# A change to a kernel

A Trainium2 kernel in raw Bass. Each change is traced through the code before it is run; then its result is given, and at the end why.

## The inputs

From the reference program:

~~~python
kernel_name = 'mk_adj_preln_d4_adj_r2_cf9ea5'
~~~

The reference program's inputs, by name, type and shape:

~~~text
x: float32 [8, 2048, 64]
adj: float32 [8, 2048, 2048]
L0_gnn_U: float32 [2048, 16]
L0_gnn_w_scale: float32 []
L1_gnn_W: float32 [64, 64]
L1_gnn_a: float32 [128, 1]
L2_gnn_W1: float32 [64, 64]
L2_gnn_b1: float32 [64]
L2_gnn_W2: float32 [64, 64]
L2_gnn_b2: float32 [64]
L2_gnn_W_ih: float32 [192, 64]
L2_gnn_b_ih: float32 [192]
L2_gnn_W_hh: float32 [192, 64]
L2_gnn_b_hh: float32 [192]
L3_gnn_gamma: float32 [64]
L3_gnn_beta: float32 [64]
L3_gnn_W: float32 [64, 64]
L3_gnn_b: float32 [64]
~~~

## The kernel

This version passes the check below. Parts that the changes do not touch are left out, as marked.

~~~python
from contextlib import ExitStack
import concourse.bass as bass
from concourse import mybir
ALU = mybir.AluOpType
ACT = mybir.ActivationFunctionType
AX = mybir.AxisListType.X
F32 = mybir.dt.float32
F16 = mybir.dt.float16
BF16 = mybir.dt.bfloat16
I32 = mybir.dt.int32
P = 128
CB = 4
MAT_SCALE = 1024.0
# ... lines 14 to 20 stand in the diff
RSQRT_STEPS = 11
LN_STEPS = 6 + RSQRT_STEPS
U_SCALE = 16.0
class Chain:
    def __init__(self, eng, sem, base):
        self.eng, self.sem, self.base, self.n = eng, sem, base, 0
    def do(self, ins):
        ins.then_inc(self.sem, 1)
        self.n += 1
    def settle(self, back=0):
        self.eng.wait_ge(self.sem, self.base + (self.n - back))
    def link(self, ins):
        self.do(ins)
        self.settle()
# ... lines 35 to 39 left out
        ch.link(eng.scalar_tensor_tensor(out=t, in0=y, scalar=-0.5, in1=y, op0=ALU.mult, op1=ALU.mult))
        ch.link(eng.tensor_tensor(t, t, x, ALU.mult))
        ch.link(eng.scalar_tensor_tensor(out=y, in0=t, scalar=1.5, in1=y, op0=ALU.add, op1=ALU.mult))
def gnn_kernel(nc, x, adj, U, w_scale, L1W, L1a, W1, b1, W2, b2, W_ih, b_ih, W_hh, b_hh,
               gamma, beta, L3W, L3b, out, xs, vs):
    B, N, C = x.shape
    R = U.shape[1]
    NB = N // P
    NQ = NB // CB
    D = C + 1
    UK = 3 * R
    chunks = [(n, k) for n in range(NB) for k in range(n // CB + 1)]
    NCH = len(chunks)
    first_chunk = [chunks.index((n, 0)) for n in range(NB)]
    off_diag = [min(CB, n - CB * k) for n, k in chunks]
    up_index = [sum(1 for c in off_diag[:i] if c > 0) for i in range(NCH)]
    NUP = sum(1 for c in off_diag if c > 0)
    TCH = NB * NQ
# ... lines 58 to 62 left out
    with ctx:
        def sb(name, shape, dt):
            return ctx.enter_context(nc.sbuf_tensor(name, shape, dt))
        def sem(name):
            return ctx.enter_context(nc.semaphore(name))
        mat = sb("mat", [P, NB, NB, 2, P], F16)
        rows = sb("rows", [P, 2, N], F32)
        cols = sb("cols", [P, 2, NB, P], F32)
        s1row = cols[:, 0, :, :].rearrange("p i c -> p (i c)")
        m1T = s1row
# ... lines 73 to 75 left out
        cat = sb("cat", [P, NB, 2 * C + 1], F32)
        h = cat[:, :, C:2 * C]
        h1 = cat[:, :, C:2 * C + 1]
        xt = sb("xt", [P, NB, C], F32)
        vec = sb("vec", [P, NB, 2 * D], F16)
        vec_d = sb("vec_d", [P, NB, 2 * D], F16)
        u_st = vec_d[:, :, :].rearrange("p i c -> p (i c)")[0:UK, 0:N]
        vout = vec_d[:, :, :].bitcast(F32)
        tmp = sb("tmp", [P, NB, D], F32)
        scr = sb("scr", [P, 6 * 512], F32)
        a_sum_b = scr[:, 0:1024].rearrange("p (s n) -> p s n", s=2)
# ... lines 87 to 93 stand in the diff
        t_w = scr[:, 1024:1280].rearrange("p (i c) -> p i c", i=CB)
        msum = scr[:, 1280:1280 + CB * D].rearrange("p (i c) -> p i c", i=CB)
        catT = scr[:, 1600:1600 + CB * P]
        yred = sb("yred", [P, 2, 8 * D], F32)
# ... lines 98 to 100 left out
        yq = sb("yq", [P, CB, C], F32)
        rsum = sb("rsum", [P, NB, NQ], F32)
# ... lines 103 to 109 stand in the diff
        ident16 = sb("ident16", [P, P], F16)
        zeros16 = sb("zeros16", [P, P], F16)
        ones16 = sb("ones16", [P, P], F16)
        onesf = sb("onesf", [P, P], F32)
        wa = sb("wa", [C, C + 2], F32)
        wa1 = sb("wa1", [C, P], F32)
        w1s = sb("w1s", [C, C], F32)
        w2s = sb("w2s", [C, C], F32)
        b1s = sb("b1s", [C, 1], F32)
        b2s = sb("b2s", [P, C], F32)
        wcat = sb("wcat", [P, 4 * C], F32)
        bias2 = sb("bias2", [C, 4 * C], F16)
        bn_sum = sb("bn_sum", [P, 2, C], F32)
        bn_part = yred[:, 1, 0:2 * C].rearrange("p (t c) -> p t c", t=2)
        bnv = sb("bnv", [C, 8], F32)
        gb = sb("gb", [C, 2], F32)
# ... lines 126 to 139 left out
        fin_v = [vec[:, :, :].bitcast(F32), vout]
        fin_x = [xt[:, :, :], tmp[:, :, 0:C]]
# ... lines 142 to 144 left out
        t_elu = scr[:, 2816:2816 + CB * C].rearrange("p (i c) -> p i c", c=C)
        tp = ctx.enter_context(nc.psum_tensor("tp", [P, 2, 512], F32))
        acc = [ctx.enter_context(nc.psum_tensor(f"acc{i}", [P, 3, 512], F32)) for i in range(2)]
        s_ps = acc[0][:, 0:2, :]
        y_ps = acc[0][:, 2, :]
        deg_ps = acc[1][:, 2, 0:NB]
        k_ps = [acc[1][:, i, :].bitcast(F16) for i in range(2)]
        wh_ps = acc[0][:, 0:2, :].rearrange("p a (i c) -> p (a i) c", c=C)
        s12_ps = acc[0][:, 2, 0:2 * NB].rearrange("p (i t) -> p i t", t=2)
        m_ps = acc[1][:, 1:3, :].rearrange("p a (i c) -> p (a i) c", c=C)
        gate_ps = [acc[i][:, 2, :].rearrange("p (i c) -> p i c", c=4 * C) for i in range(2)]
        w_in, set_pe, set_dve, set_pool = (sem(n) for n in ("w_in", "set_pe", "set_dve", "set_pool"))
        row_in = [sem(f"row_in{i}") for i in range(2)]
        col_in = [sem(f"col_in{i}") for i in range(2)]
        arow_in = [sem(f"arow_in{i}") for i in range(2)]
        x0_in, xr_in, x1_out, x1_in = (sem(n) for n in ("x0_in", "xr_in", "x1_out", "x1_in"))
        x3_out, v3_out = sem("x3_out"), sem("v3_out")
        w3_in, e_set = sem("w3_in"), sem("e_set")
        fin_in = [sem(f"fin_in{i}") for i in range(2)]
        fin_out = [sem(f"fin_out{i}") for i in range(2)]
        at_done, slog_done, sig_done, asum_done, kf_done, khi_done, klo_done, kup_t, kup_done = (
            sem(n) for n in ("at_done", "slog_done", "sig_done", "asum_done", "kf_done", "khi_done",
                             "klo_done", "kup_t", "kup_done"))
        deg_done, deg_read, dh_done, v0_hi, v0_done, y_done, y_read, x1_done = (
            sem(n) for n in ("deg_done", "deg_read", "dh_done", "v0_hi", "v0_done", "y_done", "y_read", "x1_done"))
        ln0_step, h0_ready, deg_step, y_step, v_step, f_step = (
            sem(n) for n in ("ln0_step", "h0_ready", "deg_step", "y_step", "v_step", "f_step"))
# ... lines 172 to 179 stand in the diff
            "msg_in", "msg_done", "cat_t", "cat_cp", "gate_mm", "rz_done", "pre_done", "n_done", "gru_done"))
        x3_ready, m3_in, v3_done = sem("x3_ready"), sem("m3_in"), sem("v3_done")
        f_mm, f_vt, f_vtcp, f_out, f_relu, f_y, f_add = (sem(n) for n in (
# ... lines 183 to 192 stand in the diff
            sp.dma_start(tmp[:, :, 0:R], U.rearrange("(i p) r -> p i r", p=P)).then_inc(w_in, 16)
            sp.dma_start(wsc[:, :], w_scale.partition_broadcast(P)).then_inc(w_in, 16)
# ... lines 195 to 210 left out
            def load_step(b, n, first):
                s = n % 2
                if not (first and n < 2):
                    back = first_chunk[n - 1] if n >= 2 else first_chunk[NB - 1] - NCH if n == 0 else 0
                    sp.wait_ge(asum_done, b * NCH + back)
# ... lines 216 to 220 left out
            def load_residual(b):
                sp.dma_start(xt[:, :, :], xv[b]).then_inc(xr_in, 16)
            def store_x1(b):
                sp.wait_ge(x1_done, b * NQ + NQ)
                sp.dma_start(xs[b], xt[:, :, :]).then_inc(x1_out, 16)
# ... lines 226 to 237 left out
            def load_row(b, i, first):
                s = i % 2
                if first and i < 2:
                    sp.wait_ge(asum_done, B * NCH)
                else:
                    sp.wait_ge(a2t_done, b * TCH + NQ * (i - 1))
                sp.dma_start(rows[:, s, :], adj_rows[b, i]).then_inc(arow_in[s], 16)
            def store_x3(b):
                sp.wait_ge(x3_ready, b + 1)
                sp.dma_start(xs[b], xt[:, :, :]).then_inc(x3_out, 16)
# ... lines 248 to 253 left out
            sp.dma_start(xt[:, :, :], xs[0]).then_inc(x1_in, 16)
            with sp.Fori(0, B - 1) as b:
# ... lines 256 to 259 left out
                sp.dma_start(xt[:, :, :], xs[b + 1]).then_inc(x1_in, 16)
# ... lines 261 to 267 left out
            sp.wait_ge(x3_out, B * 16)
            sp.wait_ge(v3_out, B * 16)
# ... lines 270 to 286 left out
            for s in range(2):
                sp.wait_ge(fin_out[s], 16 * (B // 2))
# ... lines 289 to 295 left out
        def _(pe):
# ... lines 297 to 305 left out
            for o in range(2):
                for i in range(NB):
                    ins = pe.transpose(acc[o][0:UK, i // 8, :].bitcast(F16)[:, (i % 8) * P:(i % 8 + 1) * P],
# ... lines 309 to 311 left out
            def k_step(b, n, late):
                for k in range(n // CB + 1):
# ... lines 314 to 319 left out
                    if not known(b, ck - 1):
                        pe.wait_ge(asum_done, b * NCH + (ck - 1))
                        pe.wait_ge(sig_done, b * NCH + (ck - 1))
                    for m in range(m0, m1):
                        src = cols[:, n % 2, m, :] if m < n else rows[:, n % 2, n * P:(n + 1) * P]
                        ins = pe.transpose(tp[:, ck % 2, (m - m0) * P:(m - m0 + 1) * P], src, ident[:, :])
                    ins.then_inc(at_done, 1)
# ... lines 327 to 333 stand in the diff
                off, u = off_diag[ck], up_index[ck]
                if off <= 0:
                    return
                pe.wait_ge(klo_done, b * NCH + (ck + 1))
# ... lines 338 to 344 left out
                for m in range(CB * k, CB * k + off):
                    for part in range(2):
                        pe.matmul(deg_ps[:, m:m + 1], mat[:, n, m, part, :], ones16[:, 0:1],
                                  start=False, stop=False, skip_group_check=True)
                        c = (m - CB * k) * 2 + part
                        ins = pe.transpose(k_ps[u % 2][:, c * P:(c + 1) * P], mat[:, n, m, part, :], ident16[:, :])
                ins.then_inc(kup_t, 1)
            def finish_k(b, late):
                while late:
# ... lines 354 to 372 stand in the diff
                k_step(0, n, late)
            finish_k(0, late)
            with pe.Fori(1, B) as b:
                for n in range(NB):
# ... lines 377 to 383 stand in the diff
                    if c >= 2:
                        pe.wait_ge(alo_done, b * TCH + (c - 1))
                    for j in range(CB):
# ... lines 387 to 400 stand in the diff
                pe.matmul(tp[:, c, 0:1], zeros16[:, :], ones16[:, 0:1], start=True, stop=True)
# ... lines 402 to 412 left out
            def layer1(b):
# ... lines 414 to 419 left out
                for c in range(NQ):
                    dst = acc[1][:, c, :] if c < 3 else tp[:, 0, :]
# ... lines 422 to 429 left out
                pe.wait_ge(b_ready, b + 1)
                for q in range(NQ):
                    a = acc[q % 2]
                    if q >= 2:
                        pe.wait_ge(acc_read, b * (3 * NQ) + (q - 1))
                    for bank in range(3):
                        pe.matmul(a[:, bank, 0:3 * 2 * D], zeros16[:, :],
                                  vec[:, 0:3, :].rearrange("p i c -> p (i c)"),
# ... lines 438 to 446 stand in the diff
                        ins.then_inc(g_used, 1)
                    pe.matmul(a[:, 2, 2 * 2 * D:3 * 2 * D], zeros16[:, :], vec[:, 0, :], start=False, stop=True,
                              skip_group_check=True).then_inc(acc_done, 1)
            def layer2(b):
                h_transposed(b, 2)
                for c in range(NQ):
                    dst = acc[0][0:C, c, :] if c < 3 else acc[1][0:C, 0, :]
# ... lines 454 to 460 left out
                for q in range(NQ):
# ... lines 462 to 477 stand in the diff
                for i in range(CB):
                    g = gate_ps[i // 2][:, i % 2, :]
                    pe.matmul(g, catT[:, i * P:(i + 1) * P], wcat[:, :], start=True, stop=False)
                    ins = pe.matmul(g, ones16[0:C, :], bias2[:, :], start=False, stop=True)
# ... lines 482 to 496 stand in the diff
                layer3(b, True)
            layer1(B - 1)
            layer2(B - 1)
            layer3(B - 1, False)
# ... lines 501 to 509 left out
            with pe.Fori(0, B // 2) as t:
                for s in range(2):
                    pe.wait_ge(fin_in[s], t * 32 + 32)
                    for q in range(NQ):
# ... lines 514 to 522 left out
                        for i in range(CB):
                            ins = pe.matmul(acc[c % 2][:, 0, i * C:(i + 1) * C], fin_vt[c % 2][0:D, i * P:(i + 1) * P],
# ... lines 525 to 528 left out
        def _(act):
            def k_sig(b, ck):
                w = (min(CB, chunks[ck][0] + 1 - CB * chunks[ck][1])) * P
                act.wait_ge(slog_done, b * NCH + (ck + 1))
                if not known(b, ck - 1):
                    act.wait_ge(kf_done, b * NCH + (ck - 1))
                act.activation(s_sig_b[:, ck % 2, 0:w], s_ps[:, ck % 2, 0:w], ACT.Sigmoid,
                               scale=1.0 / (U_SCALE * U_SCALE)).then_inc(sig_done, 1)
            def k_hi(b, ck):
                n, k = chunks[ck]
                m0, m1 = CB * k, min(CB * k + CB, n + 1)
                act.wait_ge(kf_done, b * NCH + (ck + 1))
                act.activation(mat[:, n, m0:m1, 0, :],
                               k_f32_b[:, ck % 2, 0:(m1 - m0) * P].rearrange("p (i c) -> p i c", c=P),
                               ACT.Copy).then_inc(khi_done, 1)
            def k_up(b, ck):
                n, k = chunks[ck]
                off, u = off_diag[ck], up_index[ck]
                if off <= 0:
                    return
                act.wait_ge(kup_t, b * NUP + (u + 1))
                act.activation(mat[:, CB * k:CB * k + off, n, :, :],
# ... lines 551 to 563 stand in the diff
            with act.Fori(1, B) as b:
                k_batch(b)
            def a_hi(b, c):
                i, k = c // NQ, c % NQ
                act.wait_ge(a2t_done, b * TCH + (c + 1))
                act.activation(mat[:, CB * k:CB * k + CB, i, 0, :],
                               tp[:, c % 2, :].rearrange("p (j c) -> p j c", c=P), ACT.Copy,
                               scale=MAT_SCALE).then_inc(ahi_done, 1)
            for c in range(TCH):
# ... lines 573 to 577 left out
            def layer1(b):
                h_copy(b, 1)
                for c in range(NQ):
                    act.wait_ge(s1_mm, b * NQ + (c + 1))
                    src = acc[1][:, c, :] if c < 3 else tp[:, 0, :]
                    act.activation(s1row[:, c * 512:(c + 1) * 512], src, ACT.Copy).then_inc(s1_cp, 1)
                act.wait_ge(coef_in, b + 1)
                act.activation(coef[:, :, :], coef[:, :, :], ACT.Exp).then_inc(coef_done, 1)
# ... lines 586 to 594 stand in the diff
                    act.wait_ge(m1_mm, b * NQ + (c + 1))
                    src = acc[0][0:C, c, :] if c < 3 else acc[1][0:C, 0, :]
                    act.activation(m1T[0:C, c * 512:(c + 1) * 512], src, ACT.Relu, bias=b1s[:, 0:1]).then_inc(m1_cp, 1)
                act.wait_ge(m_sum, b + 1)
                act.activation(vec[:, :, 0:C], tmp[:, :, 0:C], ACT.Relu, scale=VEC_SCALE).then_inc(v_hi, 1)
                def gate_copies(q):
                    act.wait_ge(cat_t, b * NQ + (q + 1))
                    if q >= 1:
                        act.wait_ge(gate_mm, b * NQ + q)
                    act.activation(catT, tp[:, q % 2, :], ACT.Copy).then_inc(cat_cp, 1)
                    act.wait_ge(gate_mm, b * NQ + (q + 1))
                    if q >= 1:
                        act.wait_ge(gru_done, b * NQ + q)
# ... lines 608 to 622 stand in the diff
                if follow:
                    for c in range(TCH):
                        a_hi(b + 1, c)
                    act.wait_ge(v3_out, b * 16 + 16)
            with act.Fori(0, B - 1) as b:
# ... lines 628 to 630 left out
            layer1(B - 1)
            layer2(B - 1)
            layer3(B - 1, False)
            with act.Fori(0, B // 2) as t:
                for c in range(2 * NQ):
# ... lines 636 to 640 left out
                    act.activation(fin_r[c % 2], acc[c % 2][:, 0, 0:CB * C], ACT.Relu, scale=0.99).then_inc(f_relu, 1)
        @block.gpsimd
        def _(pool):
# ... lines 644 to 655 left out
            with pool.Fori(0, B) as b:
                for ck, (n, k) in enumerate(chunks):
                    m0, m1 = CB * k, min(CB * k + CB, n + 1)
                    pool.wait_ge(khi_done, b * NCH + (ck + 1))
                    pool.tensor_tensor(mat[:, n, m0:m1, 1, :],
                                       k_f32_b[:, ck % 2, 0:(m1 - m0) * P].rearrange("p (i c) -> p i c", c=P),
# ... lines 662 to 670 stand in the diff
        @block.vector
        def _(dve):
# ... lines 673 to 692 left out
            ch.link(dve.tensor_tensor(u_nat[:, 0, :, 2 * R:3 * R], u16, u_nat[:, 0, :, 0:R], ALU.subtract))
            ch.do(dve.tensor_copy(u_nat[:, 0, :, R:2 * R], u_nat[:, 0, :, 0:R]))
            ch.do(dve.tensor_copy(u_nat[:, 1, :, 0:R], u_nat[:, 0, :, 0:R]))
            ch.do(dve.tensor_copy(u_nat[:, 1, :, R:2 * R], u_nat[:, 0, :, 2 * R:3 * R]))
            ch.do(dve.tensor_copy(u_nat[:, 1, :, 2 * R:3 * R], u_nat[:, 0, :, 0:R]))
            ch.do(dve.tensor_tensor(bsum[:, 0:2 * C], bih[:, 0:2 * C], bhh[:, 0:2 * C], ALU.add))
            ch.do(dve.tensor_copy(bsum[:, 2 * C:3 * C], bih[:, 2 * C:3 * C]))
            ch.link(dve.tensor_copy(bsum[:, 3 * C:4 * C], bhh[:, 2 * C:3 * C]))
            ch.link(dve.tensor_copy(bhi, bsum))
            ch.link(dve.tensor_tensor(blo, bsum, bhi, ALU.subtract))
            ch.do(dve.tensor_copy(bias2[0:1, :], bhi[0:1, :]))
            ch.do(dve.tensor_copy(bias2[32:33, :], blo[32:33, :]))
# ... lines 705 to 719 left out
            def k_sum(b, ck):
# ... lines 721 to 724 left out
                dve.wait_ge(at_done, b * NCH + (ck + 1))
                if not known(b, ck - 1):
                    dve.wait_ge(kf_done, b * NCH + (ck - 1))
                dve.tensor_tensor(a_sum_b[:, ck % 2, 0:w], rows[:, n % 2, CB * k * P:CB * k * P + w],
                                  tp[:, ck % 2, 0:w], ALU.add).then_inc(asum_done, 1)
            def k_mul(b, ck):
                n, k = chunks[ck]
                w = min(CB, n + 1 - CB * k) * P
                dve.wait_ge(sig_done, b * NCH + (ck + 1))
                dve.wait_ge(asum_done, b * NCH + (ck + 1))
                if not known(b, ck - 1):
                    dve.wait_ge(klo_done, b * NCH + (ck - 1))
# ... lines 737 to 739 left out
            def y_post(b, q):
                dve.wait_ge(y_done, b * NQ + (q + 1))
                if q == 0:
                    dve.wait_ge(xr_in, b * 16 + 16)
                dve.tensor_reduce(yq[:, :, :], y_ps.rearrange("p (i s c) -> p i c s", s=2, c=C), AX,
                                  ALU.add).then_inc(y_read, 1)
                dve.wait_ge(y_read, b * NQ + (q + 1))
                dve.tensor_tensor(yq[:, :, :], yq[:, :, :],
                                  dscale[:, CB * q:CB * q + CB].unsqueeze(2).to_broadcast([P, CB, C]),
                                  ALU.mult).then_inc(y_step, 1)
                dve.wait_ge(y_step, b * NQ + (q + 1))
                dve.tensor_tensor(xt[:, CB * q:CB * q + CB, :], xt[:, CB * q:CB * q + CB, :], yq[:, :, :],
                                  ALU.add).then_inc(x1_done, 1)
                dve.wait_ge(x1_done, b * NQ + (q + 1))
            def k_batch(b, last):
                for ck in range(NCH + 1):
                    n = chunks[ck][0] if ck < NCH else NB
                    if last is not None and n % CB == 0 and n > 0 and (n == NB or chunks[ck][1] == 0):
                        y_post(last, n // CB - 1)
                    if ck < NCH:
# ... lines 760 to 762 left out
                    if ck < NCH and chunks[ck][1] == 0:
# ... lines 764 to 768 left out
                ch = Chain(dve, deg_step, b * DEG_STEPS)
                dve.wait_ge(kf_done, b * NCH + NCH)
# ... lines 771 to 777 left out
                ch.do(dve.tensor_scalar(dscale, dinv, wsc[:, 0:1], UNSCALE, ALU.mult, ALU.mult))
# ... lines 779 to 781 left out
                dve.scalar_tensor_tensor(out=vec[:, :, C:2 * C], in0=tmp[:, :, 0:C], scalar=VEC_SCALE,
                                         in1=vec[:, :, 0:C], op0=ALU.mult, op1=ALU.subtract).then_inc(v0_done, 1)
                assert ch.n == DEG_STEPS, ch.n
            k_batch(0, None)
            with dve.Fori(1, B) as b:
                k_batch(b, b - 1)
            def a_lo(b, c):
                i, k = c // NQ, c % NQ
                dve.wait_ge(ahi_done, b * TCH + (c + 1))
                dve.scalar_tensor_tensor(out=mat[:, CB * k:CB * k + CB, i, 1, :],
                                         in0=tp[:, c % 2, :].rearrange("p (j c) -> p j c", c=P), scalar=MAT_SCALE,
                                         in1=mat[:, CB * k:CB * k + CB, i, 0, :], op0=ALU.mult,
                                         op1=ALU.subtract).then_inc(alo_done, 1)
            for c in range(TCH):
                if c % (NQ * CB) == 0 and c > 0:
                    y_post(B - 1, c // (NQ * CB) - 1)
                a_lo(0, c)
            y_post(B - 1, NQ - 1)
            def wide(v, q=None):
                if q is None:
                    return v.unsqueeze(2).to_broadcast([P, NB, C])
                return v[:, CB * q:CB * q + CB].unsqueeze(2).to_broadcast([P, CB, C])
            def layer1(b, ch):
                dve.wait_ge(x1_in, b * 16 + 16)
                layer_norm(ch, xt[:, :, :], h_ready)
                s1, s2 = s12_ps[:, :, 0], s12_ps[:, :, 1]
                dve.wait_ge(wh_mm, b + 1)
                dve.tensor_reduce(small[:, 0:1], s2, AX, ALU.max).then_inc(mx_in, 1)
# ... lines 810 to 815 left out
                ch.link(dve.scalar_tensor_tensor(out=tn, in0=var, scalar=0.2, in1=var, op0=ALU.mult, op1=ALU.max))
                ch.do(dve.tensor_tensor(coef[:, 0, :], var, tn, ALU.subtract))
# ... lines 818 to 824 stand in the diff
                ch.link(dve.tensor_scalar(coef[:, 2:4, :], coef[:, 2:4, :], ATT_SCALE, None, ALU.mult))
                for t in range(2):
                    w = coef[:, 2 + t, :]
                    if t == 1:
                        ch.settle()
                    ch.do(dve.tensor_tensor(tmp[:, :, 0:C], wh_ps, wide(w), ALU.mult))
                    dve.tensor_copy(tmp[:, :, C:D], w.unsqueeze(2)).then_inc(bw_ready, 1)
                    dve.wait_ge(bw_hi, b * 2 + (t + 1))
                    v = (vec, vec_d)[t]
                    ins = dve.tensor_tensor(v[:, :, D:2 * D], tmp[:, :, :], v[:, :, 0:D], ALU.subtract)
                    if t == 0:
                        ch.do(ins)
# ... lines 837 to 856 stand in the diff
                    for bank in range(3):
                        k = min(3, 2 * CB - 3 * bank)
                        ins = dve.tensor_reduce(nsum[:, 3 * bank:3 * bank + k, :],
                                                a[:, bank, 0:k * 2 * D].rearrange("p (i s c) -> p i c s", s=2, c=D),
                                                AX, ALU.add)
                    ins.then_inc(acc_read, 1)
                    dve.wait_ge(acc_read, b * (3 * NQ) + (q + 1))
                    for t in range(2):
                        ch.do(dve.tensor_tensor(nwt[:, CB * t:CB * t + CB, :], nsum[:, CB * t:CB * t + CB, :],
                                                coef[:, t, CB * q:CB * q + CB].unsqueeze(2).to_broadcast([P, CB, D]),
                                                ALU.mult))
                    ch.settle()
                    ch.link(dve.tensor_tensor(nsum[:, 0:CB, :], nwt[:, 0:CB, :], nwt[:, CB:2 * CB, :], ALU.add))
                    den = tn[:, 0:CB]
                    ch.link(dve.reciprocal(den.unsqueeze(2), nsum[:, 0:CB, C:D]))
                    ch.link(dve.tensor_tensor(yq[:, :, :], nsum[:, 0:CB, 0:C],
                                              den.unsqueeze(2).to_broadcast([P, CB, C]), ALU.mult))
                    dve.tensor_scalar(t_elu, yq[:, :, :], 0.0, None, ALU.min).then_inc(elu_in, 1)
                    return q
                def post_end(q):
                    dve.wait_ge(elu_exp, b * NQ + (q + 1))
                    ch.link(dve.scalar_tensor_tensor(out=yq[:, :, :], in0=yq[:, :, :], scalar=0.0, in1=t_elu,
                                                     op0=ALU.max, op1=ALU.add))
# ... lines 880 to 893 stand in the diff
            def layer2(b, ch):
                layer_norm(ch, xt[:, :, :], h_ready)
# ... lines 896 to 898 left out
                ch.do(dve.memset(vec[:, :, C:D], VEC_SCALE))
                ch.do(dve.memset(vec[:, :, 2 * D - 1:2 * D], 0.0))
                dve.wait_ge(v_hi, b * 2 + 1)
                ch.link(dve.tensor_scalar(tmp[:, :, 0:C], tmp[:, :, 0:C], 0.0, VEC_SCALE, ALU.max, ALU.mult))
                dve.tensor_tensor(vec[:, :, D:D + C], tmp[:, :, 0:C], vec[:, :, 0:C], ALU.subtract).then_inc(v_ready, 1)
                def message(q):
                    dve.wait_ge(acc_done, b * (3 * NQ) + NQ + (q + 1))
                    if q >= 1:
                        dve.wait_ge(msg_done, b * NQ + q)
                    for k in range(2):
                        ins = dve.tensor_reduce(msum[:, 2 * k:2 * k + 2, :],
                                                acc[q % 2][:, k, 0:4 * D].rearrange("p (i s c) -> p i c s", s=2, c=D),
                                                AX, ALU.add)
                    ins.then_inc(acc_read, 1)
                    dve.wait_ge(acc_read, b * (3 * NQ) + NQ + (q + 1))
# ... lines 914 to 920 stand in the diff
                        ch.do(dve.scalar_tensor_tensor(out=t_w[:, s, :], in0=t_rz[:, s, 0:C], scalar=1.0,
                                                       in1=gate_ps[k][:, :, 3 * C:4 * C], op0=ALU.add, op1=ALU.mult))
                    ch.settle()
                    for k in range(2):
                        s = slice(2 * k, 2 * k + 2)
# ... lines 926 to 931 stand in the diff
                                                     op0=ALU.add, op1=ALU.mult))
# ... lines 933 to 942 stand in the diff
                dve.wait_ge(x3_ready, b + 1)
                rsqrt(ch, dve, dinv, deg, tn)
                ch.do(dve.tensor_tensor(tmp[:, :, 0:C], h, wide(dinv), ALU.mult))
# ... lines 946 to 949 left out
                dve.scalar_tensor_tensor(out=vec[:, :, D:2 * D], in0=tmp[:, :, :], scalar=VEC_SCALE,
                                         in1=vec[:, :, 0:D], op0=ALU.mult, op1=ALU.subtract).then_inc(v_ready, 1)
                dve.wait_ge(v_ready, b * 2 + 2)
                ch.link(dve.tensor_tensor(tmp[:, :, 0:C], h, h, ALU.mult))
                ch.do(dve.tensor_reduce(bn_part[:, 0, :], h.rearrange("p i c -> p c i"), AX, ALU.add))
                ch.link(dve.tensor_reduce(bn_part[:, 1, :], tmp[:, :, 0:C].rearrange("p i c -> p c i"), AX, ALU.add))
                ch.link(dve.tensor_tensor(bn_sum[:, :, :], bn_sum[:, :, :], bn_part[:, :, :], ALU.add))
                def post(q):
                    ch.settle()
                    dve.wait_ge(acc_done, b * (3 * NQ) + 2 * NQ + (q + 1))
                    for k in range(2):
                        ins = dve.tensor_reduce(msum[:, 2 * k:2 * k + 2, :],
                                                acc[q % 2][:, k, 0:4 * D].rearrange("p (i s c) -> p i c s", s=2, c=D),
                                                AX, ALU.add)
                    ins.then_inc(acc_read, 1)
                    dve.wait_ge(acc_read, b * (3 * NQ) + 2 * NQ + (q + 1))
                    ch.link(dve.tensor_tensor(msum, msum, sqd[:, CB * q:CB * q + CB].unsqueeze(2)
                                              .to_broadcast([P, CB, D]), ALU.mult))
                    ins = dve.tensor_tensor(vout[:, CB * q:CB * q + CB, :], msum, h1[:, CB * q:CB * q + CB, :], ALU.add)
                    if q == NQ - 1:
                        ins.then_inc(v3_done, 1)
                    else:
                        ch.do(ins)
                if follow:
                    for c in range(TCH):
                        a_lo(b + 1, c)
                        if c % (NQ * CB) == 3 and c > 3:
                            post(c // (NQ * CB) - 1)
                    post(NQ - 1)
                else:
                    for q in range(NQ):
                        post(q)
            def layers(b, follow):
                ch = Chain(dve, v_step, b * V_STEPS)
                layer1(b, ch)
                layer2(b, ch)
                layer3(b, ch, follow)
                assert ch.n == V_STEPS, ch.n
            with dve.Fori(0, B - 1) as b:
                layers(b, True)
            layers(B - 1, False)
# ... lines 991 to 995 left out
            ch.link(dve.tensor_scalar(bnv[:, 0:2], tp[0:C, 0, 0:2], 1.0 / (B * N), None, ALU.mult))
            ch.link(dve.tensor_tensor(vr, mu, mu, ALU.mult))
            ch.link(dve.tensor_tensor(vr, ex2, vr, ALU.subtract))
# ... lines 999 to 1002 left out
            ch.link(dve.tensor_tensor(sh, gb[:, 1:2], t1, ALU.subtract))
            ch.do(dve.tensor_scalar(fold[:, 0:C], ident[0:C, 0:C], sc, None, ALU.mult))
# ... lines 1005 to 1009 left out
            with dve.Fori(0, B // 2) as t:
                for s in range(2):
                    dve.wait_ge(fin_in[s], t * 32 + 32)
                    for q in range(NQ):
                        c = s * NQ + q
                        dve.wait_ge(f_relu, t * (2 * NQ) + (c + 1))
                        dve.scalar_tensor_tensor(out=fin_y[c % 2], in0=acc[c % 2][:, 0, 0:CB * C], scalar=0.01,
                                                 in1=fin_r[c % 2], op0=ALU.mult, op1=ALU.add).then_inc(f_y, 1)
                        dve.wait_ge(f_y, t * (2 * NQ) + (c + 1))
                        xq = fin_x[s][:, CB * q:CB * q + CB, :]
# ... lines 1020 to 1042 left out
~~~

## The check

Each version is built for the chip and then run in the instruction-level simulator with its race detector on. The run must end, and the outputs must be finite and agree with the reference within bounds. A version can fail by a data race, a semaphore race, a deadlock, NaN or inf, wrong values, a read of memory that it has not written, or a refusal by the build. The simulator fills memory that was never written with NaN and refuses most reads of bytes that still belong to an earlier tile. The race detector takes semaphore waits and drains, with what follows from them, as order. Queue order serves between TensorE's matmuls and transposes, except in the row-tile case below; on another engine it does not order a compute instruction's write after an earlier compute instruction's read, whatever the distance. It also counts as data races, when nothing orders them, two engines on one PSUM bank and 32-partition quadrant, reads included; two matmuls from different row tiles of one tiling mode into one bank and quadrant; and two Pool instructions in which different Q7 cores both read or both write the same 16 partitions, the cores being counted from each operand's start partition. A wait on an engine's compute instruction covers its earlier compute instructions. Most reads of SBUF or PSUM bytes last written under another tensor's name are refused, padding included.

## Change 1, to the kernel above

~~~diff
--- before.py
+++ after.py
@@ -14,7 +14,9 @@
 VEC_SCALE = 64.0
 UNSCALE = 1.0 / (MAT_SCALE * VEC_SCALE)
 ATT_SCALE = 1024.0
-RING = 3
+RING = 5
+LATE = 4
+STEEP = float(2 ** 40)
 LN_EPS = 1e-5
 BN_EPS = 1e-5
 DEG_EPS = 1e-12
@@ -87,7 +89,7 @@
         s_sig_b = scr[:, 1024:2048].rearrange("p (s n) -> p s n", s=2)
         k_f32_b = scr[:, 2048:3072].rearrange("p (s n) -> p s n", s=2)
         half = scr[:, :].bitcast(F16).rearrange("p (s n) -> p s n", n=512)
-        pos_b, mask_b, g1_b, g2_b = (half[:, a:z, :] for a, z in ((0, 2), (2, 5), (5, 8), (8, 11)))
+        pos_b, neg_b = half[:, 0:RING, :], half[:, RING:2 * RING, :]
         t_rz = scr[:, 0:512].rearrange("p (i c) -> p i c", i=CB)
         t_pre = scr[:, 512:768].rearrange("p (i c) -> p i c", i=CB)
         t_n = scr[:, 768:1024].rearrange("p (i c) -> p i c", i=CB)
@@ -103,7 +105,7 @@
         st = sb("st", [P, 8, NB], F32)
         mean, var, rstd, tn, dscale, deg, dinv, sqd = (st[:, i, :] for i in range(8))
         coef = sb("coef", [P, 4, NB], F32)
-        s2neg = sb("s2neg", [P, NB], F32)
+        s2st = sb("s2st", [P, NB], F32)
         small = sb("small", [P, 4], F32)
         wsc = sb("wsc", [P, 1], F32)
         ident = sb("ident", [P, P], F32)
@@ -172,8 +174,9 @@
         a2t_done, ahi_done, alo_done = (sem(n) for n in ("a2t_done", "ahi_done", "alo_done"))
         h_ready, ht_t, ht_cp, wh_mm, s1_mm, s1_cp, mx_in, mx_t, mx_r, mx_b = (sem(n) for n in (
             "h_ready", "ht_t", "ht_cp", "wh_mm", "s1_mm", "s1_cp", "mx_in", "mx_t", "mx_r", "mx_b"))
-        coef_in, coef_done, bw_ready, bw_hi, b_ready, g1_done, g2_done, g_used = (sem(n) for n in (
-            "coef_in", "coef_done", "bw_ready", "bw_hi", "b_ready", "g1_done", "g2_done", "g_used"))
+        nb_done = sem("nb_done")
+        coef_in, coef_done, bw_ready, bw_hi, b_ready, g1_done, g2_pool, g2_dve, pos_done, g_used = (sem(n) for n in (
+            "coef_in", "coef_done", "bw_ready", "bw_hi", "b_ready", "g1_done", "g2_pool", "g2_dve", "pos_done", "g_used"))
         acc_done, acc_read, elu_in, elu_exp, m1_mm, m1_cp, m_mm, m_sum, v_hi, v_ready = (sem(n) for n in (
             "acc_done", "acc_read", "elu_in", "elu_exp", "m1_mm", "m1_cp", "m_mm", "m_sum", "v_hi", "v_ready"))
         msg_in, msg_done, cat_t, cat_cp, gate_mm, rz_done, pre_done, n_done, gru_done = (sem(n) for n in (
@@ -183,10 +186,13 @@
             "f_mm", "f_vt", "f_vtcp", "f_out", "f_relu", "f_y", "f_add"))
         def known(b, k):
             return isinstance(b, int) and b * NCH + k <= 0
+        def pool_g2(g):
+            return g - g // 3
+        POOL_G2 = pool_g2(TCH)
         block = ctx.enter_context(nc.Block())
         W_DMAS = 17
         SET_POOL, SET_IDENT, SET_WAT, SET_WA, SET_DVE = 10, 1, 16, 20, 22
-        DEG_STEPS, V_STEPS = 3 + RSQRT_STEPS, 266
+        DEG_STEPS, V_STEPS = 3 + RSQRT_STEPS, 138
         F_SUMS, F_FOLD, F_ALL = 1, 21, 22
         @block.sync
         def _(sp):
@@ -327,7 +333,7 @@
                     pe.matmul(s_ps[:, ck % 2, 0:(m1 - m0) * P], u_st[:, n * P:(n + 1) * P],
                               u_mv[:, m0 * P:m1 * P], start=True, stop=True).then_inc(slog_done, 1)
                     late.append(ck)
-                    if len(late) > 2:
+                    if len(late) > LATE:
                         upper(b, late.pop(0))
             def upper(b, ck):
                 n, k = chunks[ck]
@@ -354,19 +360,21 @@
                     upper(b, late.pop(0))
                 pe.matmul(deg_ps, zeros16[:, :], zeros16[:, 0:NB], start=False, stop=True,
                           skip_group_check=True).then_inc(deg_done, 1)
-            def y_block(b, i):
-                if i == 0:
+            def y_block(b, i, part=None):
+                if part is not None and part > 0:
+                    pass
+                elif i == 0:
                     pe.wait_ge(v0_done, b + 1)
                     pe.wait_ge(kup_done, b * NUP + NUP)
-                if i % CB == 0 and i > 0:
+                elif i % CB == 0:
                     pe.wait_ge(y_read, b * NQ + i // CB)
                 o = (i % CB) * P
-                for j in range(NB):
+                for j in range(NB) if part is None else range(CB * part, CB * part + CB):
                     pe.matmul(y_ps[:, o:o + P], mat[:, j, i, 0, :], vec[:, j, 0:2 * C],
                               start=(j == 0), stop=False, skip_group_check=True)
                     ins = pe.matmul(y_ps[:, o:o + C], mat[:, j, i, 1, :], vec[:, j, 0:C],
                                     start=False, stop=(j == NB - 1), skip_group_check=True)
-                if i % CB == CB - 1:
+                if i % CB == CB - 1 and part in (None, NQ - 1):
                     ins.then_inc(y_done, 1)
             late = []
             for n in range(NB):
@@ -377,7 +385,7 @@
                     y_block(b - 1, n)
                     k_step(b, n, late)
                 finish_k(b, late)
-            def a_step(b, i):
+            def a_step(b, i, beside=None):
                 pe.wait_ge(arow_in[i % 2], b * (16 * USES) + 16 * (i // 2 + 1))
                 for k in range(NQ):
                     c = i * NQ + k
@@ -387,14 +395,16 @@
                         ins = pe.transpose(tp[:, c % 2, j * P:(j + 1) * P],
                                            rows[:, i % 2, (CB * k + j) * P:(CB * k + j + 1) * P], ident[:, :])
                     ins.then_inc(a2t_done, 1)
+                    if beside is not None:
+                        beside(k)
+            y_block(B - 1, 0)
             for n in range(NB):
-                y_block(B - 1, n)
-                a_step(0, n)
-            def vec_block(a, o, i, ins_vec):
-                for j in range(NB):
-                    pe.matmul(a[:, o:o + 2 * D], mat[:, j, i, 0, :], ins_vec[:, j, :],
+                a_step(0, n, (lambda k: y_block(B - 1, n + 1, k)) if n + 1 < NB else None)
+            def vec_part(a, o, i, js):
+                for j in js:
+                    pe.matmul(a[:, o:o + 2 * D], mat[:, j, i, 0, :], vec[:, j, :],
                               start=(j == 0), stop=False, skip_group_check=True)
-                    ins = pe.matmul(a[:, o:o + D], mat[:, j, i, 1, :], ins_vec[:, j, 0:D],
+                    ins = pe.matmul(a[:, o:o + D], mat[:, j, i, 1, :], vec[:, j, 0:D],
                                     start=False, stop=(j == NB - 1), skip_group_check=True)
                 return ins
             def full_array(c):
@@ -438,9 +448,12 @@
                                   start=True, stop=False, skip_group_check=True)
                     for j in range(NB):
                         g = q * NB + j
-                        pe.wait_ge(g2_done, b * TCH + (g + 1))
+                        if g % 3 < 2:
+                            pe.wait_ge(g2_pool, b * POOL_G2 + pool_g2(g + 1))
+                        else:
+                            pe.wait_ge(g2_dve, b * (TCH - POOL_G2) + (g + 1 - pool_g2(g + 1)))
                         for s in range(2 * CB):
-                            m = (g1_b, g2_b)[s // CB][:, g % RING, (s % CB) * P:(s % CB + 1) * P]
+                            m = (pos_b, neg_b)[s // CB][:, g % RING, (s % CB) * P:(s % CB + 1) * P]
                             ins = pe.matmul(a[:, s // 3, (s % 3) * 2 * D:(s % 3 + 1) * 2 * D], m,
                                             (vec, vec_d)[s // CB][:, j, :], start=False,
                                             stop=(j == NB - 1), skip_group_check=True)
@@ -462,16 +475,21 @@
                     if q >= 2:
                         pe.wait_ge(acc_read, b * (3 * NQ) + NQ + (q - 1))
                     for i in range(CB):
-                        ins = vec_block(acc[q % 2][:, i // 2, :], (i % 2) * 2 * D, CB * q + i, vec)
-                    ins.then_inc(acc_done, 1)
-                    if q >= 1:
-                        gates(b, q - 1)
+                        ins = vec_part(acc[q % 2][:, i // 2, :], (i % 2) * 2 * D, CB * q + i, range(NB))
+                        if i == CB - 1:
+                            ins.then_inc(acc_done, 1)
+                        if q >= 1 and i == 1:
+                            cat_transposed(b, q - 1)
+                        if q >= 1 and i == 2:
+                            gates(b, q - 1)
+                cat_transposed(b, NQ - 1)
                 gates(b, NQ - 1)
-            def gates(b, q):
+            def cat_transposed(b, q):
                 pe.wait_ge(msg_done, b * NQ + (q + 1))
                 for i in range(CB):
                     ins = pe.transpose(tp[:, q % 2, i * P:(i + 1) * P], cat[:, CB * q + i, 0:2 * C], ident[:, :])
                 ins.then_inc(cat_t, 1)
+            def gates(b, q):
                 pe.wait_ge(cat_cp, b * NQ + (q + 1))
                 if q >= 1:
                     pe.wait_ge(pre_done, b * NQ + q)
@@ -482,15 +500,21 @@
                 ins.then_inc(gate_mm, 1)
             def layer3(b, follow):
                 pe.wait_ge(v_ready, b * 2 + 2)
-                for q in range(NQ):
-                    if q >= 2:
+                def block_part(i, k):
+                    q = i // CB
+                    if q >= 2 and i % CB == 0 and k == 0:
                         pe.wait_ge(acc_read, b * (3 * NQ) + 2 * NQ + (q - 1))
-                    for i in range(CB):
-                        ins = vec_block(acc[q % 2][:, i // 2, :], (i % 2) * 2 * D, CB * q + i, vec)
-                        if i == CB - 1:
-                            ins.then_inc(acc_done, 1)
-                        if follow:
-                            a_step(b + 1, CB * q + i)
+                    ins = vec_part(acc[q % 2][:, (i % CB) // 2, :], (i % 2) * 2 * D, i, range(CB * k, CB * k + CB))
+                    if i % CB == CB - 1 and k == NQ - 1:
+                        ins.then_inc(acc_done, 1)
+                for k in range(NQ):
+                    block_part(0, k)
+                for i in range(NB):
+                    if follow:
+                        a_step(b + 1, i, (lambda k: block_part(i + 1, k)) if i + 1 < NB else None)
+                    elif i + 1 < NB:
+                        for k in range(NQ):
+                            block_part(i + 1, k)
             with pe.Fori(0, B - 1) as b:
                 layer1(b)
                 layer2(b)
@@ -551,13 +575,13 @@
                                k_ps[u % 2][:, 0:off * 2 * P].rearrange("p (m s c) -> p m s c", s=2, c=P),
                                ACT.Copy).then_inc(kup_done, 1)
             def k_batch(b):
-                for ck in range(NCH + 3):
+                for ck in range(NCH + LATE + 1):
                     if ck < NCH:
                         k_sig(b, ck)
                     if 1 <= ck <= NCH:
                         k_hi(b, ck - 1)
-                    if ck >= 3:
-                        k_up(b, ck - 3)
+                    if ck >= LATE + 1:
+                        k_up(b, ck - LATE - 1)
                 act.wait_ge(dh_done, b + 1)
                 act.activation(vec[:, :, 0:C], tmp[:, :, 0:C], ACT.Copy, scale=VEC_SCALE).then_inc(v0_hi, 1)
             k_batch(0)
@@ -586,9 +610,18 @@
                 for t in range(2):
                     act.wait_ge(bw_ready, b * 2 + (t + 1))
                     act.activation((vec, vec_d)[t][:, :, 0:D], tmp[:, :, :], ACT.Copy).then_inc(bw_hi, 1)
-                for q in range(NQ):
-                    act.wait_ge(elu_in, b * NQ + (q + 1))
-                    act.activation(t_elu, t_elu, ACT.Exp).then_inc(elu_exp, 1)
+                for g in range(TCH):
+                    q, j = g // NB, g % NB
+                    if g >= RING:
+                        act.wait_ge(g_used, b * TCH + (g - RING + 1))
+                    act.activation(pos_b[:, g % RING, :], s1row[:, q * 512:(q + 1) * 512], ACT.Sigmoid,
+                                   bias=s2st[:, j:j + 1], scale=STEEP).then_inc(pos_done, 1)
+                    if q >= 1 and j == 5:
+                        elu(b, q - 1)
+                elu(b, NQ - 1)
+            def elu(b, q):
+                act.wait_ge(elu_in, b * NQ + (q + 1))
+                act.activation(t_elu, t_elu, ACT.Exp).then_inc(elu_exp, 1)
             def layer2(b):
                 h_copy(b, 2)
                 for c in range(NQ):
@@ -608,15 +641,19 @@
                     for i in range(2):
                         ins = act.activation(t_rz[:, 2 * i:2 * i + 2, :], gate_ps[i][:, :, 0:2 * C], ACT.Tanh, scale=0.5)
                     ins.then_inc(rz_done, 1)
+                def n_gate(q):
                     act.wait_ge(pre_done, b * NQ + (q + 1))
                     act.activation(t_n, t_pre, ACT.Tanh).then_inc(n_done, 1)
                 for q in range(NQ):
+                    if q >= 1:
+                        gate_copies(q - 1)
                     act.wait_ge(msg_in, b * NQ + (q + 1))
                     act.activation(cat[:, CB * q:CB * q + CB, 0:C], msum[:, :, 0:C], ACT.Relu,
                                    scale=UNSCALE).then_inc(msg_done, 1)
                     if q >= 1:
-                        gate_copies(q - 1)
+                        n_gate(q - 1)
                 gate_copies(NQ - 1)
+                n_gate(NQ - 1)
             def layer3(b, follow):
                 act.wait_ge(m3_in, b + 1)
                 act.activation(vec[:, :, 0:D], tmp[:, :, :], ACT.Copy, scale=VEC_SCALE).then_inc(v_hi, 1)
@@ -662,9 +699,10 @@
                                        mat[:, n, m0:m1, 0, :], ALU.subtract).then_inc(klo_done, 1)
             with pool.Fori(0, B) as b:
                 for g in range(TCH):
-                    pool.wait_ge(g1_done, b * TCH + (g + 1))
-                    pool.tensor_tensor(g2_b[:, g % RING, :], mask_b[:, g % RING, :], g1_b[:, g % RING, :],
-                                       ALU.subtract).then_inc(g2_done, 1)
+                    if g % 3 < 2:
+                        pool.wait_ge(g1_done, b * TCH + (g + 1))
+                        pool.tensor_tensor(neg_b[:, g % RING, :], neg_b[:, g % RING, :], pos_b[:, g % RING, :],
+                                           ALU.subtract).then_inc(g2_pool, 1)
             pool.wait_ge(x3_ready, B)
             pool.memset(e_last[:, 0:C], 0.0).then_inc(e_set, 1)
             pool.memset(e_last[:, C:D], 1.0).then_inc(e_set, 1)
@@ -818,7 +856,7 @@
                 ch.do(dve.scalar_tensor_tensor(out=coef[:, 1, :], in0=var, scalar=0.2, in1=tn, op0=ALU.mult,
                                                op1=ALU.subtract))
                 ch.do(dve.tensor_scalar(coef[:, 2, :], s2, top, None, ALU.subtract))
-                ch.do(dve.tensor_scalar(s2neg[:, :], s2, -1.0, None, ALU.mult))
+                ch.do(dve.tensor_scalar(s2st[:, :], s2, STEEP, None, ALU.mult))
                 ch.settle(1)
                 dve.tensor_scalar(coef[:, 3, :], coef[:, 2, :], 0.2, None, ALU.mult).then_inc(coef_in, 1)
                 dve.wait_ge(coef_done, b + 1)
@@ -837,20 +875,22 @@
                     else:
                         ins.then_inc(b_ready, 1)
                 dve.wait_ge(s1_cp, b * NQ + NQ)
-                def masks(g):
+                def neighbours(g):
                     q, j = g // NB, g % NB
                     if g >= RING:
                         dve.wait_ge(g_used, b * TCH + (g - RING + 1))
-                    ch.do(dve.tensor_scalar(mask_b[:, g % RING, :].rearrange("p (i c) -> p i c", c=P),
-                                            mat[:, j, CB * q:CB * q + CB, 0, :], 0.0, None, ALU.is_gt))
-                    if g >= 2:
-                        dve.wait_ge(g1_done, b * TCH + (g - 1))
-                    ch.do(dve.tensor_scalar(pos_b[:, g % 2, :], s1row[:, q * 512:(q + 1) * 512], s2neg[:, j:j + 1],
-                                            None, ALU.is_gt))
-                def positive(g, back):
-                    ch.settle(back)
-                    dve.tensor_tensor(g1_b[:, g % RING, :], mask_b[:, g % RING, :], pos_b[:, g % 2, :],
+                    dve.tensor_scalar(neg_b[:, g % RING, :].rearrange("p (i c) -> p i c", c=P),
+                                      mat[:, j, CB * q:CB * q + CB, 0, :], 0.0, None, ALU.is_gt).then_inc(nb_done, 1)
+                def positive(g):
+                    dve.wait_ge(nb_done, b * TCH + (g + 1))
+                    dve.wait_ge(pos_done, b * TCH + (g + 1))
+                    dve.tensor_tensor(pos_b[:, g % RING, :], neg_b[:, g % RING, :], pos_b[:, g % RING, :],
                                       ALU.mult).then_inc(g1_done, 1)
+                def negative(g):
+                    if g % 3 == 2:
+                        dve.wait_ge(g1_done, b * TCH + (g + 1))
+                        dve.tensor_tensor(neg_b[:, g % RING, :], neg_b[:, g % RING, :], pos_b[:, g % RING, :],
+                                          ALU.subtract).then_inc(g2_dve, 1)
                 def post(q):
                     a = acc[q % 2]
                     dve.wait_ge(acc_done, b * (3 * NQ) + (q + 1))
@@ -880,14 +920,16 @@
                     x_q = xt[:, CB * q:CB * q + CB, :]
                     ch.link(dve.scalar_tensor_tensor(out=x_q, in0=yq[:, :, :], scalar=-1.0, in1=x_q,
                                                      op0=ALU.add, op1=ALU.add))
-                for g in range(TCH + 1):
+                for g in range(TCH + 2):
                     if g < TCH:
-                        masks(g)
-                    if g >= 1:
-                        positive(g - 1, 2 if g < TCH else 0)
-                    if g >= NB and g % NB == 3:
+                        neighbours(g)
+                    if 1 <= g <= TCH:
+                        positive(g - 1)
+                    if g >= 2:
+                        negative(g - 2)
+                    if NB <= g < TCH and g % NB == 4:
                         post(g // NB - 1)
-                    if g >= NB and g % NB == 5:
+                    if NB <= g < TCH and g % NB == 8:
                         post_end(g // NB - 1)
                 post(NQ - 1)
                 post_end(NQ - 1)
@@ -914,7 +956,6 @@
                     dve.tensor_scalar(deg[:, CB * q:CB * q + CB].unsqueeze(2), msum[:, :, C:D], UNSCALE, None,
                                       ALU.mult).then_inc(msg_in, 1)
                 def gru(q):
-                    hq, xq = h[:, CB * q:CB * q + CB, :], xt[:, CB * q:CB * q + CB, :]
                     dve.wait_ge(rz_done, b * NQ + (q + 1))
                     for k in range(2):
                         s = slice(2 * k, 2 * k + 2)
@@ -926,6 +967,8 @@
                         ins = dve.scalar_tensor_tensor(out=t_pre[:, s, :], in0=t_w[:, s, :], scalar=0.5,
                                                        in1=gate_ps[k][:, :, 2 * C:3 * C], op0=ALU.mult, op1=ALU.add)
                     ins.then_inc(pre_done, 1)
+                def gru_end(q):
+                    hq, xq = h[:, CB * q:CB * q + CB, :], xt[:, CB * q:CB * q + CB, :]
                     dve.wait_ge(n_done, b * NQ + (q + 1))
                     ch.link(dve.tensor_tensor(t_w, hq, t_n, ALU.subtract))
                     ch.link(dve.scalar_tensor_tensor(out=t_w, in0=t_rz[:, :, C:2 * C], scalar=1.0, in1=t_w,
@@ -933,10 +976,13 @@
                     ch.link(dve.scalar_tensor_tensor(out=t_w, in0=t_w, scalar=0.5, in1=t_n, op0=ALU.mult, op1=ALU.add))
                     dve.tensor_tensor(xq, xq, t_w, ALU.add).then_inc(gru_done, 1)
                 for q in range(NQ):
+                    if q >= 1:
+                        gru(q - 1)
                     message(q)
                     if q >= 1:
-                        gru(q - 1)
+                        gru_end(q - 1)
                 gru(NQ - 1)
+                gru_end(NQ - 1)
                 dve.wait_ge(gru_done, b * NQ + NQ)
             def layer3(b, ch, follow):
                 layer_norm(ch, xt[:, :, :], x3_ready)
~~~

### Trace

1. Hunks in order:
 - RING goes 3 to 5; LATE=4 and STEEP=2^40 are new.
 - `pos_b`/`neg_b` take `half` slots 0:5 and 5:10.
 - `s2neg` becomes `s2st`.
 - Semaphores nb_done, g2_pool, g2_dve and pos_done are new; g2_done goes.
 - `pool_g2` is new; V_STEPS goes 266 to 138.
 - PE `upper` lags by LATE chunks; `y_block` gains `part`; `a_step` gains `beside`.
 - The loop at B-1 is re-interleaved; `vec_block` becomes `vec_part`.
 - PE mask waits are split between Pool and DVE.
 - Layer 2 splits `cat_transposed` from `gates`; layer 3 is cut into parts.
 - ACT: `k_up` lag, sigmoid masks, `elu`, `n_gate`.
 - Pool subtracts only g%3<2.
 - DVE: `neighbours`/`positive`/`negative`, post positions, `gru_end`.

2. Sizes. `t_rz` takes 512 columns for CB=4 pairs of 2C, so C=64 and D=65. The split `c < 3 else tp` suggests NQ=4, NB=16, TCH=64. `half` has 12 slots of 512 F16. Ten are used, ending at F32 column 2560, while `t_elu` starts at 2816, so they do not overlap.

3. V_STEPS. The old `masks` made two `ch.do` calls for each of 64 g, 128 in all. The new mask code makes none, and the layer 2 split keeps its chain calls. 266-128=138, which matches.

4. Mask counts. `pool_g2(g) = g - g//3`: pool_g2(1)=1, pool_g2(3)=2, pool_g2(64)=43. Indices 2, 5, ..., 62 make 21 for DVE. At g=2, PE waits g2_dve for 3-2=1. At g=63, g2_pool is 43. The waits match the increments.

5. Is `s1row` ordered before the ACT sigmoid, which ACT itself copied? DVE waits `coef_done`, from an ACT instruction after the copies, then increments `bw_ready`, for which ACT waits before the sigmoids. `s2st` was written on DVE before `bw_ready` too. Ordered.

6. Ring trips. Sigmoid(5) writes slot 0 after g_used 1. PE reached that count only after g2_pool 1, behind g1_done 1, so DVE, Pool and PE are done with the slot. `neighbours(5)` has the same wait. `positive(g)` waits nb_done and pos_done g+1. At g=20 DVE runs `post(0)`, needing PE through g=15, whose masks are all issued by then. ACT reaches `elu(0)` after sigmoid 21, needing g_used 17; g=16 has its `positive` at DVE step 17. `post_end(0)` comes at g=24, and sigmoid 23 needs g_used 19, which is reachable. The last `post(3)` and `elu(3)` both follow the loops. No cycle.

7. Values. The sigmoid argument is 2^40·s1+2^40·s2, whose sign is that of s1+s2, and it saturates to 0 or 1. mask·pos and mask-pos then give the same two masks as before, barring near ties.

8. LATE. At chunk ck, PE transposes `upper(ck-4)`. A k_ps slot reused by u%2 would need kup from chunk ck-6 or earlier, issued by ACT at its step ck-1 or earlier. ACT's loop to NCH+4 covers the last chunk, NCH-1. The `upper` wait lines 338-344 are left out; the printed order shows no cycle.

9. The loop at B-1. PE now issues `y_block(B-1, 0)`, then for each n `a_step(0, n, (lambda k: y_block(B-1, n + 1, k)) ...)`. Inside `a_step`, `beside(k)` runs right after the transposes of c=i*NQ+k. For n=0, c=0 is followed by block 1 part 0, which waits for nothing. Column n is rewritten by `a_hi` only after block n was read, and block n+1 reads another column. The data order is sound.

10. What does the first part of a block with i%CB==0 wait for? At n=3, k=0, c=12: the transposes are issued, then `y_block(B-1, 4, 0)`. Part is 0, so the `part > 0` branch is skipped; i is not 0; `elif i % CB == 0` gives `pe.wait_ge(y_read, (B-1)*NQ + 1)`. Transposes c=13, 14, 15 stand behind that wait in PE's stream.

11. Who raises y_read to (B-1)*NQ+1? Only `y_post(B-1, 0)`. `k_batch(b, b - 1)` covers batches up to B-2. The unchanged DVE loop has `if c % (NQ * CB) == 0 and c > 0: y_post(B - 1, c // (NQ * CB) - 1)` before `a_lo(0, c)`, so the first call is at c=16. Before it DVE must finish a_lo(0,13), a_lo(0,14) and a_lo(0,15).

12. Does a_lo(0,13) have its input? It waits `ahi_done` 14. ACT's `a_hi(0,13)` waits `a2t_done` 14. PE has incremented a2t_done 13 times, for c=0 to 12; the fourteenth is behind the y_read wait. So PE waits on DVE, DVE on ACT and ACT on PE. Earlier, block 4 was issued after the whole of `a_step(0, 3)`, with a2t_done at 16, letting DVE reach c=16. The closed circle holds for any NQ above 1: PE stops after c=3*NQ and DVE posts at c=4*NQ.

13. Layer 3 has the same shape. `block_part(8, 0)` runs inside a_step 7 after c=28 and waits acc_read for post(0), which DVE issues after a_lo of c=19. Block 12 waits after c=44, and post(1) comes at c=35. That placement has slack, unlike the y loop.

14. Layer 2, q=1. PE's `cat_transposed(0)` after i==1 waits msg_done 1. ACT gives it after msg_in 1, from DVE `message(0)`, and acc_done 1 was already issued. `gates(0)` waits cat_cp, which ACT's `gate_copies(0)` gives before its wait for msg_in 2. DVE `gru(0)` precedes `message(1)`. No circle for the first trip.

15. Weighing. The masks, counts and order of layer 1 hold on the printed lines. The circle at batch B-1, c=12 to 16, rests almost only on printed lines and compile-time counts, lies before layer 1, and is met on every schedule. The forecast is a hang there, with PE held on y_read.

Verdict before the run: it deadlocks (chance of passing: 3 in 100).

### Result

The version deadlocked.

~~~text
DeadlockException: Deadlock detected!
simulate(): machine quiescent with 56 timeline(s) still parked — deadlock:
  core 0 I-10263: parked on SemWait { wait: SyncWait { sync_type: semaphore, id: 164, ant_name: Some("g1_done"), wait_mode: sem_ge_reg, wait_value: None, wait_reg: Some("Pool_tmp_10260") }, receive_overhead_ns: 35 }
  core 0 I-11457: parked on SemWait { wait: SyncWait { sync_type: semaphore, id: 146, ant_name: Some("ahi_done"), wait_mode: sem_ge_imm, wait_value: Some(14), wait_reg: None }, receive_overhead_ns: 7 }
  core 0 I-3274: parked on SemWait { wait: SyncWait { sync_type: semaphore, id: 137, ant_name: Some("y_read"), wait_mode: sem_ge_imm, wait_value: Some(29), wait_reg: None }, receive_overhead_ns: 29 }
[cut]
~~~

## Trying a fix

Step 12 found it: `y_read` 29 is (B-1)*NQ+1 on PE, and `ahi_done` 14 holds DVE before a_lo(0,13). `y_post(B-1, 0)` must precede that. Pool's `g1_done` is idle layer 1 work. The message is cut. Step 13 clears layer 3.

~~~diff
--- before.py
+++ after.py
@@ -832,8 +832,7 @@
                                          op1=ALU.subtract).then_inc(alo_done, 1)
             for c in range(TCH):
-                if c % (NQ * CB) == 0 and c > 0:
-                    y_post(B - 1, c // (NQ * CB) - 1)
+                if c % (NQ * CB) == NQ * (CB - 1):
+                    y_post(B - 1, c // (NQ * CB))
                 a_lo(0, c)
-            y_post(B - 1, NQ - 1)
             def wide(v, q=None):
                 if q is None:
~~~

The posts move to c=12, 28, 44 and 60. Blocks 3, 7, 11 and 15 end beside c=11, 27, 43 and 59, so each `y_done` precedes its post, and each post precedes the `a_lo` that PE's wait blocks. Four posts remain and no count changes. The risks are the left-out SP order behind `xr_in`, which the first post now meets four chunks sooner, and a race in the reworked layers, which have not run yet. Chance of passing: 82 in 100.

The patched version passed the check.

The pass confirms that `y_post` at c=12, 28, 44 and 60 breaks the cycle, and that the retained layer 3 placement holds; the patched version was not run on a chip. It cures the fault, adds no surplus order and gives up no part of the change. The forecast's "each post precedes the `a_lo` that PE's wait blocks" fits three posts: no `y_read` wait stands after block 12. Its SP risk was a guess at left-out lines.

## Why change 1 failed

The rule comes from the code: each engine's stream stays in order behind an unmet wait. Before the change all of `a_step(0, 3)` preceded block 4, so `a2t_done` reached 16 before PE waited and DVE could reach its post. A chip would hang too, since the waits cannot be met on any schedule (not run); the Trainium skill lists an unsatisfiable set of semaphore waits as a cause of hangs.

The trace in hindsight. The cause named is the one reported; steps 10 to 12 decided it. Step 8 rested on left-out wait lines of `upper`. The patched version, which keeps LATE, RING and V_STEPS as they were, passes the check, which settles that doubt and those on the mask ring and the chain count. Step 13's slack recounts correctly: block 8 waits after c=28 for a post made after c=19. The patched version leaves that layer 3 placement alone and passes, so the run bears the step out.

To carry over. When work that holds a wait is moved ahead into a step loop whose steps another engine consumes, recount at which index each moved wait now stands. Then compare it with the index at which the engine that satisfies it gets there, including the later steps it must finish first.
